# A change to a kernel

A Trainium2 kernel in raw Bass. Each change is traced through the code before it is run; then its result is given, and at the end why.

## The inputs

From the reference program:

~~~python
kernel_name = 'mk_audio_tower_d2_tok_audfeat1024_r4_2c8c79'
~~~

The reference program's inputs, by name, type and shape:

~~~text
x: float32 [16, 256, 256]
L0_attn_Wq: float32 [16, 16, 256]
L0_attn_bq: float32 [16, 16]
L0_attn_Wk: float32 [16, 16, 256]
L0_attn_bk: float32 [16, 16]
L0_attn_Wv: float32 [16, 16, 256]
L0_attn_bv: float32 [16, 16]
L0_ffn_gate_w: bfloat16 [32, 256]
L0_ffn_bias: float32 [32]
L0_ffn_W1: bfloat16 [32, 256, 128]
L0_ffn_W3: bfloat16 [32, 256, 128]
L0_ffn_W2: bfloat16 [32, 128, 256]
L0_ffn_sw1: bfloat16 [128, 256]
L0_ffn_sw3: bfloat16 [128, 256]
L0_ffn_sw2: bfloat16 [256, 128]
L1_attn_Qw: float32 [256, 256]
L1_attn_Kw: float32 [256, 256]
L1_attn_Vw: float32 [256, 256]
L1_ffn_router_w: float32 [8, 256]
L1_ffn_w1: float32 [8, 256, 1024]
L1_ffn_w2: float32 [8, 1024, 256]
~~~

## The kernel

This version passes the check below. Parts that the changes do not touch are left out, as marked.

~~~python
from contextlib import ExitStack
import concourse.bass as bass
from concourse import mybir
ALU = mybir.AluOpType
ACT = mybir.ActivationFunctionType
AX = mybir.AxisListType
F32 = mybir.dt.float32
F32R = mybir.dt.float32r
BF16 = mybir.dt.bfloat16
U32 = mybir.dt.uint32
I32 = mybir.dt.int32
P = 128
TILES = 16
D = 256
KD = D // P
TOKENS = TILES * P
HEADS, HEAD = 16, 16
GROUPS = 4
E0, K0, CAP0, I0 = 32, 4, 256, 128
# ... lines 20 to 28 left out
        self.nc, self.made, self.half = nc, {}, ""
# ... lines 30 to 36 left out
        self.made, self.half = {}, "_2"
# ... lines 38 to 41 left out
        self.par = const % 2
    def lap(self):
        return self.const // 2 if self.loop is None else self.loop + self.const // 2
    def made(self, eng, sem, per=1, n=None):
        eng.wait_ge(sem, self.t * per + (per if n is None else n))
    def before(self, eng, sem, back, per=1, n=None):
        if self.const >= back:
            eng.wait_ge(sem, (self.t - back) * per + (per if n is None else n))
        else:
            assert self.loop is None
# ... lines 52 to 57 left out
    def at(loop, const):
        def tile_at(lag):
            c = const - lag
            if loop is None and not 0 <= c < tiles:
                return None
            return Tile(loop, c)
        return tile_at
# ... lines 65 to 71 left out
def settle(eng, sem):
    eng.sem_inc(sem, 1)
def bc(ap, shape):
    return ap.to_broadcast(shape)
# ... lines 76 to 78 left out
        self.S = Sems(nc)
    def sb(self, name, shape, dt, ctx=None):
        return (ctx or self.ctx).enter_context(self.nc.sbuf_tensor(name, shape, dt))
def allocate(k):
    nc, sb = k.nc, k.sb
    k.psum = k.ctx.enter_context(nc.psum_tensor("psum", [P, 8, 512], F32))
    k.bank = [k.psum[:, i] for i in range(8)]
    k.h = sb("residual", [P, TILES, D], F32)
    k.ident = sb("ident", [P, P], F32)
    k.ident_bf = sb("ident_bf", [P, P], BF16)
    k.causal = sb("causal", [P, P], BF16)
    k.before = sb("before", [P, P], BF16)
    k.ones_bf = sb("ones_bf", [P, P], BF16)
    k.zeros = sb("zeros", [P, D], F32)
    k.nhalf = sb("nhalf", [P, 1], F32)
    k.parity = sb("parity", [P, 2], F32)
# ... lines 95 to 100 left out
    k.stats = sb("stats", [P, 2, 6], F32)
    k.agg = sb("agg", [P, 2, 2], F32)
    k.eps = sb("eps", [P, 2], F32)
    k.mv = sb("mv", [P, TILES, 2], F32)
    k.rstd = sb("rstd", [P, TILES], F32)
# ... lines 106 to 109 left out
    k.gate = sb("gate", [P, KD, E0], F32)
    k.gate_bf = sb("gate_bf", [P, KD, E0], BF16)
    k.bias = sb("bias", [P, E0], F32)
    k.router = sb("router", [P, KD, E1], F32)
    k.count0 = sb("count0", [P, 2, E0], BF16)
    k.count1 = sb("count1", [P, E1], BF16)
    k.first_ctx = ExitStack()
    k.zhi, k.zlo = (sb(n, [P, KD, TOKENS], F32R, k.first_ctx) for n in ("zhi", "zlo"))
    k.table0 = nc.dram_tensor("table0", (E0 * CAP0 + P, 2), U32).ap()
# ... lines 119 to 122 left out
def setup(k):
    nc, S, io = k.nc, k.S, k.io
    n0, n1 = (E0 * CAP0 + P) // P, (E1 * STRIDE1 + P) // P
    with ExitStack() as ctx:
# ... lines 127 to 135 left out
        def _(sp):
            def zeros(rows, sem):
                view = rows.rearrange("(c p) d -> p c d", p=P)
# ... lines 139 to 157 left out
        def _(act):
# ... lines 159 to 167 left out
        def _(pool):
            pool.memset(k.ident[:], 0.0).then_inc(S("filled"), 1)
            pool.memset(k.causal[:], 0.0).then_inc(S("filled"), 1)
            pool.memset(k.ones_bf[:], 1.0).then_inc(S("filled"), 1)
# ... lines 172 to 191 left out
        def _(dve):
# ... lines 193 to 201 left out
            dve.tensor_scalar(init0[:, :, 0], low0[:], float(TOKENS), None, ALU.add).then_inc(S("init_made"), 1)
            dve.tensor_scalar(init1[:, :, 0], low1[:], float(TOKENS), None, ALU.add).then_inc(S("init_made"), 1)
            dve.tensor_scalar(k.parity[:, 0:1], k.parity_i[:, 0:1], -1.0, 1.0, ALU.mult, ALU.add).then_inc(S("init_made"), 1)
            dve.tensor_copy(k.parity[:, 1:2], k.parity_i[:, 1:2]).then_inc(S("init_made"), 1)
# ... lines 206 to 209 left out
def token_attention(k):
    nc, S = k.nc, k.S
    with ExitStack() as ctx:
        sb = lambda n, s, d: k.sb("ta_" + n, s, d, ctx)
        bank = k.bank
        xin, xT = sb("xin", [P, 2, D], F32), sb("xT", [P, 2, KD, P], F32)
        mx, shift = sb("mx", [P, 2], F32), sb("shift", [P, 2], F32)
        probs, total, recip = sb("probs", [P, 2, P], F32), sb("total", [P, 2], F32), sb("recip", [P, 2], F32)
        pT = sb("pT", [P, 2, P], F32)
        scale = D ** -0.5
        block = ctx.enter_context(nc.Block())
        DEPTH, FIRST = 3, 6
        @block.sync
        def _(sp):
            def body(at):
                if t := at(0):
                    t.before(sp, S("ta_xT_turned"), 2)
                    sp.dma_start(xin[:, t.par], k.io["x"][t.t, ::2, :]).then_inc(S(f"ta_xin{t.par}"), 16)
            steps(sp, body, TILES, DEPTH, FIRST)
        @block.tensor
        def _(pe):
            def body(at):
                if t := at(0):
                    pe.wait_ge(S(f"ta_xin{t.par}"), t.lap() * 16 + 16)
                    t.before(pe, S("ta_xT"), 2)
                    for c in range(KD):
                        mm = pe.transpose(bank[t.par][:, c * P:(c + 1) * P], xin[:, t.par, c * P:(c + 1) * P], k.ident[:])
                    mm.then_inc(S("ta_xT_turned"), 1)
                if t := at(1):
                    t.made(pe, S("ta_xT"))
                    t.before(pe, S("ta_probs"), 2)
                    for c in range(KD):
                        mm = pe.matmul(bank[2 + t.par][:, 0:P], xT[:, t.par, c], xT[:, t.par, c], start=c == 0, stop=c == KD - 1)
                    mm.then_inc(S("ta_scores"), 1)
                if t := at(2):
                    t.made(pe, S("ta_probs"))
                    t.before(pe, S("ta_pT"), 2)
                    pe.transpose(bank[4 + t.par][:, 0:P], probs[:, t.par], k.ident[:]).then_inc(S("ta_pT_turned"), 1)
                if t := at(3):
                    t.made(pe, S("ta_pT"))
                    t.before(pe, S("ta_h"), 2)
                    pe.matmul(bank[6 + t.par][:, 0:D], pT[:, t.par], k.h[:, t.t, :], start=True, stop=True).then_inc(S("ta_out"), 1)
            steps(pe, body, TILES, DEPTH, FIRST)
        @block.scalar
        def _(act):
            act.preload_act_table(ACT.Exp)
            def body(at):
                if t := at(0):
                    t.made(act, S("ta_xT_turned"))
                    t.before(act, S("ta_scores"), 2)
                    act.copy(xT[:, t.par].rearrange("p c q -> p (c q)"), bank[t.par][:, 0:D]).then_inc(S("ta_xT"), 1)
                if t := at(1):
                    t.made(act, S("ta_shift"))
                    t.before(act, S("ta_pT_turned"), 2)
                    act.activation(probs[:, t.par], bank[2 + t.par][:, 0:P], ACT.Exp, bias=shift[:, t.par:t.par + 1],
                                   scale=scale, accum_out=total[:, t.par:t.par + 1]).then_inc(S("ta_probs"), 1)
            steps(act, body, TILES, DEPTH, FIRST)
        @block.vector
        def _(dve):
            def body(at):
                if t := at(3):
                    t.made(dve, S("ta_probs"))
                    t.before(dve, S("ta_h"), 2)
                    dve.reciprocal(recip[:, t.par:t.par + 1], total[:, t.par:t.par + 1]).then_inc(S("ta_recip"), 1)
                if t := at(1):
                    t.made(dve, S("ta_scores"))
                    t.before(dve, S("ta_shift"), 2)
                    dve.tensor_reduce(mx[:, t.par:t.par + 1], bank[2 + t.par][:, 0:P], AX.X, ALU.max).then_inc(S("ta_max"), 1)
                if t := at(3):
                    t.made(dve, S("ta_recip"))
                    t.made(dve, S("ta_out"))
                    dve.tensor_scalar(k.h[:, t.t, :], bank[6 + t.par][:, 0:D], recip[:, t.par:t.par + 1], None,
                                      ALU.mult).then_inc(S("ta_h"), 1)
                if t := at(1):
                    t.made(dve, S("ta_max"))
                    t.before(dve, S("ta_probs"), 2)
                    dve.tensor_scalar(shift[:, t.par:t.par + 1], mx[:, t.par:t.par + 1], -scale, None,
                                      ALU.mult).then_inc(S("ta_shift"), 1)
                if t := at(3):
                    t.made(dve, S("ta_h"))
                    settle(dve, S("settled_dve"))
                    dve.bn_stats(k.stats[:, t.par], k.h[:, t.t, :]).then_inc(S("ta_stats"), 1)
# ... lines 292 to 295 left out
                if t := at(3):
                    t.made(dve, S("ta_stats"))
                    settle(dve, S("settled_dve"))
                    dve.bn_aggr(k.agg[:, t.par], k.stats[:, t.par]).then_inc(S("ta_mv"), 1)
                    t.made(dve, S("ta_mv"))
                    dve.tensor_tensor(k.mv[:, t.t, :], k.agg[:, t.par], k.eps[:], ALU.add).then_inc(S("ta_ve"), 1)
            steps(dve, body, TILES, DEPTH, FIRST)
        @block.gpsimd
        def _(pool):
            with pool.Fori(0, TILES) as t:
                pool.wait_ge(S("ta_ve"), t + 1)
                pool.tensor_tensor(k.rstd[:, bass.ds(t, 1)], k.mv[:, t, 1:2], k.nhalf[:], ALU.pow)
def head_attention(k):
    nc, S = k.nc, k.S
    with ExitStack() as ctx:
        sb = lambda n, s, d: k.sb("ha_" + n, s, d, ctx)
        bank = k.bank
        z, zT = sb("z", [P, 2, D], F32), sb("zT", [P, 2, KD, P], F32)
        q = [sb(f"q{o}", [P, 2, 2, P], F32) for o in range(2)]
# ... lines 315 to 321 stand in the diff
        z2, z2T = sb("z2", [P, 2, D], F32), sb("z2T", [P, 2, KD, P], F32)
        eg, s1 = sb("eg", [P, 2, E0], F32), sb("s1", [P, 2, E0], F32)
        gate, biased = sb("gate", [P, 2, E0], F32), sb("biased", [P, 2, E0], F32)
        top, topi = sb("top", [P, 2, 8], F32), sb("topi", [P, 2, 8], U32)
        choice = sb("choice", [P, 2, K0], F32)
        onehot, picked = sb("onehot", [P, 2, K0, E0], F32), sb("picked", [P, 2, K0, E0], F32)
        ranked = sb("ranked", [P, 2, K0, E0], F32)
        chosen = sb("chosen", [P, 2, E0], BF16)
        w, wsum, wr = sb("w", [P, 2, K0], F32), sb("wsum", [P, 2, 2], F32), sb("wr", [P, 2, 1], F32)
        rank, kept = sb("rank", [P, 2, K0], F32), sb("kept", [P, 2, K0], F32)
        slot, slot2 = sb("slot", [P, 2, K0], F32), sb("slot2", [P, 2, K0], F32)
# ... lines 333 to 339 stand in the diff
        @block.tensor
        def _(pe):
# ... lines 342 to 350 stand in the diff
                rows = slice(32 * g, 32 * g + 32)
                for n in range(4):
                    mm = pe.matmul(b[:, n * P:(n + 1) * P], q[n % 2][rows, t.par, n // 2], kT[rows, t.par, n // 2],
                                   start=n == 0, stop=False, skip_group_check=True)
                mm = pe.matmul(b[:].rearrange("p (n q) -> p n q", n=4), k.ident_bf[:], bc(k.causal[:].unsqueeze(1), [P, 4, P]),
                               start=False, stop=True, skip_group_check=True)
                mm.then_inc(S("ha_scores"), 1)
            def turn_probs(t, g):
                t.made(pe, S("ha_probs"), 4, g + 1)
# ... lines 360 to 363 left out
                for n in range(4):
                    c = (4 * g + n) * P
                    mm = pe.transpose(bank[B_PT + g % 2][:, n * P:(n + 1) * P], probs[:, t.par, c:c + P], k.ident[:])
                mm.then_inc(S("ha_pT_turned"), 1)
            def weigh(t, g):
                t.made(pe, S("ha_pT"), 4, g + 1)
                if g == 0:
                    t.made(pe, S("ha_v"))
                    t.before(pe, S("ha_o"), 1)
                for n in range(4):
                    head = 8 * (n // 2) + 2 * g + n % 2
                    mm = pe.matmul(bank[B_O][:, head * (HEAD + 1):(head + 1) * (HEAD + 1)], pT[:, g, n * P:(n + 1) * P],
# ... lines 376 to 382 stand in the diff
                    turn_probs(p, 0)
# ... lines 384 to 390 stand in the diff
                if s:
# ... lines 392 to 412 stand in the diff
                                           start=d == 0, stop=d == KD - 1)
                    mm.then_inc(S("ha_q_projected"), 1)
                if s:
                    scores(s, 2)
                if p:
                    turn_probs(p, 2)
                    weigh(p, 1)
                if f:
                    f.before(pe, S("ha_v"), 1)
                    for c in range(2):
                        for d in range(KD):
                            pe.matmul(bank[B_KV][:, c * P:(c + 1) * P], wk[:, d, c * P:(c + 1) * P], zT[:, f.par, d],
                                      start=d == 0, stop=d == KD - 1)
# ... lines 426 to 452 stand in the diff
            act.preload_act_table(ACT.Exp)
            def copy_probs(t, g):
                t.made(act, S("ha_pT_turned"), 4, g + 1)
# ... lines 456 to 484 stand in the diff
                    exponentials(s, 2)
                if f:
                    f.made(act, S("ha_kv_projected"))
                    f.before(act, S("ha_scores"), 2, 4)
# ... lines 489 to 506 stand in the diff
            for par in range(2):
                dve.memset(v[:, par, :, HEAD:HEAD + 1], 1.0)
                for c in range(2):
# ... lines 510 to 527 stand in the diff
                dve.tensor_scalar(s1[:, r.par], eg[:, r.par], 1.0, None, ALU.add).then_inc(S("r0_s1"), 1)
                yield
                r.made(dve, S("r0_s1"))
                dve.reciprocal(gate[:, r.par], s1[:, r.par]).then_inc(S("r0_gate"), 1)
                yield
                r.made(dve, S("r0_gate"))
                dve.tensor_tensor(biased[:, r.par], gate[:, r.par], k.bias[:], ALU.add).then_inc(S("r0_biased"), 1)
                yield
                r.made(dve, S("r0_biased"))
                settle(dve, S("settled_dve"))
                dve.max(top[:, r.par], biased[:, r.par]).then_inc(S("r0_top"), 1)
                yield
                r.made(dve, S("r0_top"))
                settle(dve, S("settled_dve"))
                dve.max_index(topi[:, r.par], top[:, r.par], biased[:, r.par]).then_inc(S("r0_topi"), 1)
                yield
                r.made(dve, S("r0_topi"))
                dve.tensor_copy(choice[:, r.par], topi[:, r.par, 0:K0]).then_inc(S("r0_choice"), 1)
                yield
                r.made(dve, S("r0_choice"))
                dve.tensor_tensor(onehot[:, r.par], bc(k.iota_e[:].unsqueeze(1), [P, K0, E0]),
                                  bc(choice[:, r.par].unsqueeze(2), [P, K0, E0]), ALU.is_equal).then_inc(S("r0_onehot"), 1)
                yield
                r.made(dve, S("r0_onehot"))
                with nc.allow_low_precision("counts of 0 and 1"):
                    dve.tensor_reduce(chosen[:, r.par], onehot[:, r.par].rearrange("p n e -> p e n"), AX.X,
                                      ALU.add).then_inc(S("r0_chosen"), 1)
                yield
            def weights(w_):
                par = w_.par
                w_.made(dve, S("r0_ranks"))
                dve.tensor_tensor(ranked[:, par], onehot[:, par],
                                  bc(bank[B_Q][:, 2 * E0 + D:3 * E0 + D].unsqueeze(1), [P, K0, E0]), ALU.mult
                                  ).then_inc(S("r0_ranked"), 1)
                dve.tensor_tensor(picked[:, par], onehot[:, par], bc(gate[:, par].unsqueeze(1), [P, K0, E0]), ALU.mult
                                  ).then_inc(S("r0_picked"), 1)
                dve.tensor_tensor(k.count0[:, 1 - par], k.count0[:, par], chosen[:, par], ALU.add).then_inc(S("r0_counted"), 1)
                yield
                w_.made(dve, S("r0_ranked"))
                dve.tensor_reduce(rank[:, par], ranked[:, par], AX.X, ALU.add).then_inc(S("r0_rank"), 1)
                w_.made(dve, S("r0_picked"))
                dve.tensor_reduce(w[:, par], picked[:, par], AX.X, ALU.add).then_inc(S("r0_w"), 1)
                yield
                w_.made(dve, S("r0_rank"))
                dve.tensor_scalar(kept[:, par], rank[:, par], float(CAP0), None, ALU.is_lt).then_inc(S("r0_kept"), 1)
                dve.scalar_tensor_tensor(slot[:, par], choice[:, par], float(CAP0), rank[:, par], ALU.mult, ALU.add
                                         ).then_inc(S("r0_slot"), 1)
                w_.made(dve, S("r0_w"))
                dve.tensor_reduce(wsum[:, par, 0:1], w[:, par], AX.X, ALU.add).then_inc(S("r0_wsum"), 1)
                yield
                w_.made(dve, S("r0_slot"))
                w_.made(dve, S("r0_kept"))
                dve.scalar_tensor_tensor(slot2[:, par], slot[:, par], k.trash0[:, 0:1], kept[:, par], ALU.subtract,
                                         ALU.mult).then_inc(S("r0_slot2"), 1)
                w_.made(dve, S("r0_wsum"))
                dve.tensor_scalar(wsum[:, par, 1:2], wsum[:, par, 0:1], 1e-12, None, ALU.max).then_inc(S("r0_clipped"), 1)
                yield
                w_.made(dve, S("r0_slot2"))
                if w_.const >= 2:
                    dve.wait_ge(S(f"r0_scattered{par}"), w_.lap() * 16 * K0)
                dve.tensor_scalar(to[:, par], slot2[:, par], k.trash0[:, 0:1], None, ALU.add).then_inc(S("r0_to"), 1)
                w_.made(dve, S("r0_clipped"))
                dve.reciprocal(wr[:, par], wsum[:, par, 1:2]).then_inc(S("r0_wr"), 1)
                dve.tensor_copy(pay[:, par, :, 0], bc(k.ids[:, bass.ds(w_.t, 1)], [P, K0])).then_inc(S("r0_pay"), 1)
                yield
                w_.made(dve, S("r0_wr"))
# ... lines 594 to 690 stand in the diff
            for par in range(2):
                sp.wait_ge(S(f"r0_stored{par}"), 16 * TILES // 2)
def first_mixture(k):
    nc, S = k.nc, k.S
    TURN, SC = 4, CAP0 // P
    SG = 512 // P
    with ExitStack() as ctx:
        sb = lambda n, s, d: k.sb("m0_" + n, s, d, ctx)
        bank = k.bank
# ... lines 700 to 710 left out
        xh, xl = sb("xh", [P, 2, KD, CAP0], F32R), sb("xl", [P, 2, KD, CAP0], F32R)
        sg, hf = sb("sg", [P, 2, CAP0], F32), sb("hf", [P, 2, CAP0], F32)
        hh, hl = sb("hh", [P, 2, CAP0], F32R), sb("hl", [P, 2, CAP0], F32R)
# ... lines 714 to 721 left out
        def _(sp):
# ... lines 723 to 727 left out
            def weights(e, u):
                sp.dma_start(raw[:, u], k.io["moe0"][e]).then_inc(S(f"m0_raw{u}"), 16)
# ... lines 730 to 751 left out
        def _(pool):
            pool.wait_ge(S("m0_listed"), 2)
            count = pool.value_load(turns[0:1, 0:1], min_val=1, max_val=E0 // TURN)
            def gather(v, u):
                for c in range(SC):
                    pool.indirect_dma_start(out=x[:, u, c, :], out_offset=None, in_=k.z0,
                                            in_offset=bass.IndirectOffsetOnAxis(ap=slots[:, v, c, 0:1], axis=0)
# ... lines 759 to 785 left out
        def _(pe):
            pe.matmul(bank[B_C][:, 0:E0], k.ones_bf[:], k.count0[:, 0], start=True, stop=True).then_inc(S("m0_counted"), 1)
# ... lines 788 to 841 left out
        def _(act):
# ... lines 843 to 850 left out
            with act.Fori(0, count) as i:
                for pair in range(TURN // 2):
# ... lines 853 to 859 left out
                    for m, u, v in both:
                        act.wait_ge(S("m0_y"), m + 1)
                        act.wait_ge(S(f"m0_slots{v}"), i * 16 + 16)
                        for c in range(SC):
                            act.activation(yw[:, v, c], bank[B_Y + u][:, c * D:(c + 1) * D], ACT.Copy,
                                           scale=slots[:, v, c, 1:2].bitcast(F32)).then_inc(S("m0_y_weighted"), 1)
        @block.vector
        def _(dve):
# ... lines 868 to 929 left out
def last_attention(k):
    nc, S = k.nc, k.S
    with ExitStack() as ctx:
        sb = lambda n, s, d: k.sb("la_" + n, s, d, ctx)
        bank = k.bank
# ... lines 935 to 937 left out
        mx, shift = sb("mx", [P, 2], F32), sb("shift", [P, 2], F32)
        probs, total, recip = sb("probs", [P, 2, P], F32), sb("total", [P, 2], F32), sb("recip", [P, 2], F32)
# ... lines 940 to 947 left out
        chosen, both = sb("chosen", [P, 2, E1], BF16), sb("both", [P, E1], BF16)
# ... lines 949 to 951 left out
        to, pay = sb("to", [P, 2, K1], U32), sb("pay", [P, 2, K1, 2], U32)
        B_ZT, B_QK, B_V, B_S, B_PT, B_O, B_Z3T, B_R = range(8)
        LOGITS, RANKS = slice(0, 2 * E1), slice(2 * E1, 4 * E1)
        DEPTH, FIRST = 5, 8
        scale = D ** -0.5
# ... lines 957 to 960 left out
        def _(sp):
            def body(at):
                if a := at(0):
                    a.before(sp, S("la_added"), 2)
                    sp.dma_start(ac[:, a.par], k.acc[bass.ts(a.t, P), :]).then_inc(S(f"la_ac{a.par}"), 16)
                if r := at(4):
                    r.made(sp, S("la_z3"))
                    sp.dma_start(k.z1[bass.ts(r.t, P), :], z3[:, r.par]).then_inc(S(f"la_stored{r.par}"), 16)
                    r.made(sp, S("la_base"))
                    sp.dma_start(k.out[bass.ts(r.t, P), :], base[:, r.par]).then_inc(S(f"la_out{r.par}"), 16)
# ... lines 971 to 975 left out
        def _(pe):
            def body(at):
                f, s, p, r, w_ = (at(n) for n in range(1, 6))
# ... lines 979 to 1037 left out
        def _(act):
# ... lines 1039 to 1065 left out
        def _(dve):
            dve.memset(k.count1[:], 0.0).then_inc(S("la_set"), 1)
            dve.wait_ge(S("la_set"), 1)
            def norm(t, tag, stats, agg):
                t.made(dve, S(f"la_{tag}"))
                settle(dve, S("settled_dve"))
                dve.bn_stats(stats[:, t.par], k.h[:, t.t, :]).then_inc(S(f"la_{tag}_stats"), 1)
                yield
                t.made(dve, S(f"la_{tag}_stats"))
                settle(dve, S("settled_dve"))
                dve.bn_aggr(agg[:, t.par], stats[:, t.par]).then_inc(S(f"la_{tag}_mv"), 1)
                yield
                t.made(dve, S(f"la_{tag}_mv"))
                dve.tensor_tensor(k.mv[:, t.t, :], agg[:, t.par], k.eps[:], ALU.add
                                  ).then_inc(S(f"la_{tag}_ve"), 1)
                yield
            def route(rr):
# ... lines 1083 to 1113 left out
            def weights(ww):
# ... lines 1115 to 1148 left out
            def body(at):
                a, f, s, p, r, w_ = (at(n) for n in range(6))
                rr, ww = pair(r), pair(w_)
                small = weights(ww) if ww else iter(())
# ... lines 1153 to 1213 left out
        def _(pool):
            def body(at):
                a, p, r, ww = at(0), at(3), at(4), pair(at(5))
                if r:
                    r.made(pool, S("la_z3"))
                    if r.const >= 2:
                        pool.wait_ge(S(f"la_out{r.par}"), r.lap() * 16)
                    pool.tensor_tensor(base[:, r.par], k.h[:, r.t, :], z3[:, r.par], ALU.add).then_inc(S("la_base"), 1)
                for t, tag, made in ((a, "added", "a"), (p, "h", "h")):
                    if t:
                        t.made(pool, S(f"la_{tag}_ve"))
                        pool.tensor_tensor(k.rstd[:, bass.ds(t.t, 1)], k.mv[:, t.t, 1:2], k.nhalf[:], ALU.pow
                                           ).then_inc(S(f"la_{made}_rstd"), 1)
                if ww:
                    ww.made(pool, S("r1_to"))
                    ww.made(pool, S("r1_pay"), 2)
                    settle(pool, S("settled_pool"))
                    for t in range(2):
                        for n in range(K1):
                            pool.indirect_dma_start(out=k.table1, out_offset=bass.IndirectOffsetOnAxis(ap=to[:, t, n:n + 1], axis=0),
                                                    in_=pay[:, t, n, :], in_offset=None, bounds_check=E1 * STRIDE1 - 1,
                                                    oob_is_err=False).then_inc(S("r1_scattered"), 16)
            steps(pool, body, TILES, DEPTH, FIRST)
            pool.wait_ge(S("r1_scattered"), 16 * K1 * TILES)
def second_mixture(k):
    nc, S = k.nc, k.S
# ... lines 1240 to 1244 left out
    with ExitStack() as ctx:
        sb = lambda n, s, d: k.sb("m1_" + n, s, d, ctx)
        bank = k.bank
# ... lines 1248 to 1260 left out
        DEPTH, FIRST = 1, 2
# ... lines 1262 to 1268 left out
        def _(sp):
            def body(at):
                if x_ := at(0):
                    x_.before(sp, S("m1_w1_lo"), 1)
                    sp.dma_start(raw[0][:], k.io["w1"][x_.t]).then_inc(S("m1_raw1"), 16)
                    if x_.const >= 2:
                        sp.wait_ge(S("m1_added"), (x_.t - 1) * ALL)
                    sp.dma_start(slots[:, x_.par], table_rows[x_.t]).then_inc(S(f"m1_slots{x_.par}"), 16)
                    x_.before(sp, S("m1_w2_lo"), 1)
                    sp.dma_start(raw[1][:], k.io["w2"][x_.t]).then_inc(S("m1_raw2"), 16)
            steps(sp, body, E1, DEPTH, FIRST)
        @block.gpsimd
        def _(pool):
            def body(at):
                x_, c_ = at(0), at(1)
                if x_:
                    pool.wait_ge(S(f"m1_slots{x_.par}"), x_.lap() * 16 + 16)
                    x_.before(pool, S("m1_x_turned"), 2, ROUNDS)
                    settle(pool, S("settled_pool"))
                    for c in range(SC):
                        n = rows(c)
                        pool.indirect_dma_start(out=x[0:n, x_.par, c, :], out_offset=None, in_=k.z1,
                                                in_offset=bass.IndirectOffsetOnAxis(ap=slots[0:n, x_.par, c, 0:1], axis=0)
                                                ).then_inc(S(f"m1_x{x_.par}"), 16)
                if c_:
                    for c in range(SC):
                        n = rows(c)
                        c_.made(pool, S("m1_y_weighted"), SC, c + 1)
                        if c == 0:
                            c_.before(pool, S("m1_added"), 1, ALL)
                        settle(pool, S("settled_pool"))
                        pool.indirect_dma_start(out=k.out, out_offset=bass.IndirectOffsetOnAxis(ap=slots[0:n, c_.par, c, 0:1], axis=0),
                                                in_=yw[0:n, c, :], in_offset=None, compute_op=ALU.add
                                                ).then_inc(S("m1_added"), 16)
# ... lines 1303 to 1351 left out
            def body(at):
                x_, c_ = at(0), at(1)
                if c_:
                    hidden(c_)
                for c in range(SC):
                    if c_:
                        output(c_, c)
                    if x_ and c < ROUNDS:
                        turn(x_, c)
# ... lines 1361 to 1408 left out
            def body(at):
                x_, c_ = at(0), at(1)
                if c_:
                    for f in range(FC1):
                        c_.made(dve, S("m1_hh"), FC1, f + 1)
                        dve.tensor_tensor(hl[:, f], hf[:, f % 2], hh[:, f].bitcast(F32), ALU.subtract
                                          ).then_inc(S("m1_hl"), 1)
                        if f == 1:
                            lower(c_, 2)
                for c in range(SC):
                    if c == 0 and x_:
                        lower(x_, 1)
                    if c_:
                        weigh(c_, c)
                    if x_ and c < ROUNDS:
                        x_.made(dve, S("m1_xh"), ROUNDS, c + 1)
                        (to, held), (part, _) = turned(c, xl, c % 2), turned(c, xh, c % 2)
                        dve.tensor_tensor(to, held, part.bitcast(F32), ALU.subtract).then_inc(S("m1_xl"), 1)
# ... lines 1427 to 1472 left out
~~~

## The check

Each version is built for the chip and then run in the instruction-level simulator with its race detector on. The run must end, and the outputs must be finite and agree with the reference within bounds. A version can fail by a data race, a semaphore race, a deadlock, NaN or inf, wrong values, a read of memory that it has not written, or a refusal by the build. The simulator fills memory that was never written with NaN and refuses most reads of bytes that still belong to an earlier tile.

## Change 1, to the kernel above

~~~diff
--- before.py
+++ after.py
@@ -315,7 +315,7 @@
         kT = sb("kT", [P, 2, 2, P], F32)
         v = sb("v", [P, 2, HEADS, HEAD + 1], F32)
         bqm = sb("bqm", [P, 2, 2], F32)
-        mx = sb("mx", [P, 2, HEADS], F32)
+        mx, shift = sb("mx", [P, 2, HEADS], F32), sb("shift", [P, 2, HEADS], F32)
         probs = sb("probs", [P, 2, HEADS * P], F32)
         pT = sb("pT", [P, GROUPS, 4 * P], F32)
         recip, o = sb("recip", [P, 2, HEADS, 1], F32), sb("o", [P, 2, D], F32)
@@ -333,7 +333,7 @@
         to = sb("to", [P, 2, K0], U32)
         pay = sb("pay", [P, 2, K0, 2], U32)
         B_ZT, B_Q, B_S, B_PT, B_O, B_KV = 0, 1, 2, 4, 6, 7
-        DEPTH, FIRST = 4, 6
+        DEPTH, FIRST = 5, 8
         scale = HEAD ** -0.5
         wq, wk, wv = (k.wqkv[:, n] for n in range(3))
         block = ctx.enter_context(nc.Block())
@@ -342,9 +342,9 @@
             def scores(t, g):
                 b = bank[B_S + g % 2]
                 if g >= 2:
-                    t.made(pe, S("ha_centred"), 4, g - 1)
+                    t.made(pe, S("ha_probs"), 4, g - 1)
                 else:
-                    t.before(pe, S("ha_centred"), 1, 4, g + 3)
+                    t.before(pe, S("ha_probs"), 1, 4, g + 3)
                 if g == 0:
                     t.made(pe, S("ha_q"), 2)
                     t.made(pe, S("ha_k"), 2)
@@ -376,7 +376,7 @@
                                    v[:, t.par, head], start=True, stop=True)
                 mm.then_inc(S("ha_out"), 1)
             def body(at):
-                f, s, p, r, w_ = (at(n) for n in range(5))
+                e, f, s, p, r, c_ = (at(n) for n in range(6))
                 if s:
                     scores(s, 0)
                 if p:
@@ -384,7 +384,8 @@
                 if f:
                     f.made(pe, S("ha_z"))
                     f.before(pe, S("ha_zT"), 1)
-                    f.before(pe, S("r0_hi"), 4)
+                    if c_:
+                        c_.made(pe, S("r0_hi"))
                     for c in range(KD):
                         mm = pe.transpose(bank[B_ZT][:, c * P:(c + 1) * P], z[:, f.par, c * P:(c + 1) * P], k.ident[:])
                     mm.then_inc(S("ha_zT_turned"), 1)
@@ -392,21 +393,11 @@
                     scores(s, 1)
                 if p:
                     turn_probs(p, 1)
-                if r:
-                    r.made(pe, S("r0_z2"))
-                    r.before(pe, S("r0_hi"), 1)
-                    if f:
-                        f.made(pe, S("ha_zT"))
-                    for c in range(KD):
-                        mm = pe.transpose(bank[B_ZT][:, c * P:(c + 1) * P], z2[:, r.par, c * P:(c + 1) * P], k.ident[:])
-                    mm.then_inc(S("r0_z2T_turned"), 1)
-                if p:
                     weigh(p, 0)
                 if f:
                     f.made(pe, S("ha_zT"))
-                    f.before(pe, S("ha_q"), 1, 2)
-                    if w_:
-                        w_.made(pe, S("r0_ranked"))
+                    if c_:
+                        c_.made(pe, S("r0_eg"))
                     for c in range(2):
                         for d in range(KD):
                             mm = pe.matmul(bank[B_Q][:, c * P:(c + 1) * P], wq[:, d, c * P:(c + 1) * P], zT[:, f.par, d],
@@ -426,27 +417,37 @@
                     for d in range(KD):
                         mm = pe.matmul(bank[B_KV][:, D:2 * D], zT[:, f.par, d], wv[:, d], start=d == 0, stop=d == KD - 1)
                     mm.then_inc(S("ha_kv_projected"), 1)
-                if r:
-                    r.made(pe, S("r0_z2T"))
-                    if w_:
-                        w_.made(pe, S("r0_ranked"))
+                if c_:
+                    c_.made(pe, S("r0_chosen"))
+                    c_.before(pe, S("r0_counted"), 1)
                     if f:
                         f.made(pe, S("ha_q"), 2)
-                    for d in range(KD):
-                        mm = pe.matmul(bank[B_Q][:, D:D + E0], z2T[:, r.par, d], k.gate[:, d], start=d == 0, stop=d == KD - 1)
-                    mm.then_inc(S("r0_logits"), 1)
+                    pe.matmul(bank[B_Q][:, 2 * E0 + D:3 * E0 + D], k.before[:], chosen[:, c_.par], start=True, stop=False)
+                    pe.matmul(bank[B_Q][:, 2 * E0 + D:3 * E0 + D], k.ones_bf[:], k.count0[:, c_.par],
+                              start=False, stop=True).then_inc(S("r0_ranks"), 1)
                 if s:
                     scores(s, 3)
                 if p:
                     turn_probs(p, 3)
                     weigh(p, 2)
+                if r:
+                    r.made(pe, S("r0_z2"))
+                    if f:
+                        f.made(pe, S("ha_zT"))
+                    for c in range(KD):
+                        mm = pe.transpose(bank[B_ZT][:, c * P:(c + 1) * P], z2[:, r.par, c * P:(c + 1) * P], k.ident[:])
+                    mm.then_inc(S("r0_z2T_turned"), 1)
+                if p:
                     weigh(p, 3)
                 if r:
-                    r.made(pe, S("r0_chosen"))
-                    r.before(pe, S("r0_counted"), 1)
-                    pe.matmul(bank[B_Q][:, 2 * E0 + D:3 * E0 + D], k.before[:], chosen[:, r.par], start=True, stop=False)
-                    pe.matmul(bank[B_Q][:, 2 * E0 + D:3 * E0 + D], k.ones_bf[:], k.count0[:, r.par],
-                              start=False, stop=True).then_inc(S("r0_ranks"), 1)
+                    r.made(pe, S("r0_z2T"))
+                    if f:
+                        f.made(pe, S("ha_q"), 2)
+                    if c_:
+                        c_.made(pe, S("r0_ranked"))
+                    for d in range(KD):
+                        mm = pe.matmul(bank[B_Q][:, D:D + E0], z2T[:, r.par, d], k.gate[:, d], start=d == 0, stop=d == KD - 1)
+                    mm.then_inc(S("r0_logits"), 1)
             steps(pe, body, TILES, DEPTH, FIRST)
         @block.scalar
         def _(act):
@@ -456,29 +457,27 @@
                 t.before(act, S("ha_out"), 1, 4, g + 1)
                 act.copy(pT[:, g], bank[B_PT + g % 2][:]).then_inc(S("ha_pT"), 1)
             def exponentials(t, g):
-                c = slice(4 * g * P, 4 * (g + 1) * P)
-                t.made(act, S("ha_centred"), 4, g + 1)
-                act.activation(probs[:, t.par, c], probs[:, t.par, c], ACT.Exp, scale=scale).then_inc(S("ha_probs"), 1)
-            def body(at):
-                f, s, p, r = (at(n) for n in range(4))
+                t.made(act, S("ha_shift"), 4, g + 1)
+                t.before(act, S("ha_pT_turned"), 2, 4, g + 1)
+                for n in range(4):
+                    c = 4 * g + n
+                    e_ = act.activation(probs[:, t.par, c * P:(c + 1) * P], bank[B_S + g % 2][:, n * P:(n + 1) * P], ACT.Exp,
+                                        bias=shift[:, t.par, c:c + 1], scale=scale)
+                e_.then_inc(S("ha_probs"), 1)
+            def body(at):
+                e, f, s, p, r, c_ = (at(n) for n in range(6))
                 if p:
                     copy_probs(p, 0)
-                if s:
-                    exponentials(s, 0)
                 if f:
                     f.made(act, S("ha_zT_turned"))
                     f.before(act, S("ha_kv_projected"), 2)
                     act.copy(zT[:, f.par].rearrange("p c q -> p (c q)"), bank[B_ZT][:, 0:D]).then_inc(S("ha_zT"), 1)
+                if s:
+                    exponentials(s, 0)
                 if p:
                     copy_probs(p, 1)
                 if s:
                     exponentials(s, 1)
-                if r:
-                    r.made(act, S("r0_z2T_turned"))
-                    r.before(act, S("r0_lo"), 2)
-                    act.copy(z2T[:, r.par].rearrange("p c q -> p (c q)"), bank[B_ZT][:, 0:D]).then_inc(S("r0_z2T"), 1)
-                    act.copy(k.zhi[:, :, bass.ts(r.t, P)], bank[B_ZT][:, 0:D].rearrange("p (c q) -> p c q", c=KD)
-                             ).then_inc(S("r0_hi"), 1)
                 if p:
                     copy_probs(p, 2)
                 if s:
@@ -489,18 +488,23 @@
                     for c in range(2):
                         act.activation(kT[:, f.par, c], bank[B_KV][:, c * P:(c + 1) * P], ACT.Identity,
                                        bias=k.bqk[:, 1, c:c + 1]).then_inc(S("ha_k"), 1)
+                    f.before(act, S("ha_out"), 2, 4)
+                    act.copy(v[:, f.par, :, 0:HEAD], bank[B_KV][:, D:2 * D].rearrange("p (h e) -> p h e", h=HEADS)
+                             ).then_inc(S("ha_v"), 1)
+                if p:
+                    copy_probs(p, 3)
+                if r:
+                    r.made(act, S("r0_z2T_turned"))
+                    r.before(act, S("r0_lo"), 2)
+                    act.copy(z2T[:, r.par].rearrange("p c q -> p (c q)"), bank[B_ZT][:, 0:D]).then_inc(S("r0_z2T"), 1)
+                    act.copy(k.zhi[:, :, bass.ts(r.t, P)], bank[B_ZT][:, 0:D].rearrange("p (c q) -> p c q", c=KD)
+                             ).then_inc(S("r0_hi"), 1)
+                if s:
+                    exponentials(s, 3)
                 if r:
                     r.made(act, S("r0_logits"))
                     r.before(act, S("r0_s1"), 2)
                     act.activation(eg[:, r.par], bank[B_Q][:, D:D + E0], ACT.Exp, scale=-1.0).then_inc(S("r0_eg"), 1)
-                if p:
-                    copy_probs(p, 3)
-                if s:
-                    exponentials(s, 3)
-                if f:
-                    f.before(act, S("ha_out"), 2, 4)
-                    act.copy(v[:, f.par, :, 0:HEAD], bank[B_KV][:, D:2 * D].rearrange("p (h e) -> p h e", h=HEADS)
-                             ).then_inc(S("ha_v"), 1)
             steps(act, body, TILES, DEPTH, FIRST)
         @block.vector
         def _(dve):
@@ -510,18 +514,16 @@
                     dve.tensor_scalar(bqm[:, par, c:c + 1], k.bqk[:, 0, c:c + 1], k.parity[:, par:par + 1], None, ALU.mult)
             dve.memset(k.count0[:, 0], 0.0).then_inc(S("ha_set"), 1)
             dve.wait_ge(S("ha_set"), 1)
-            def centre(t, g):
-                c = 4 * g
-                view = bank[B_S + g % 2][:].rearrange("p (n q) -> p n q", n=4)
+            def shifts(t, g):
+                c = slice(4 * g, 4 * g + 4)
                 t.made(dve, S("ha_scores"), 4, g + 1)
-                t.before(dve, S("ha_centred"), 2, 4, g + 1)
-                dve.tensor_reduce(mx[:, t.par, c:c + 4], view, AX.X, ALU.max).then_inc(S("ha_max"), 1)
+                t.before(dve, S("ha_shift"), 2, 4, g + 1)
+                dve.tensor_reduce(mx[:, t.par, c], bank[B_S + g % 2][:].rearrange("p (n q) -> p n q", n=4), AX.X, ALU.max
+                                  ).then_inc(S("ha_max"), 1)
                 yield
                 t.made(dve, S("ha_max"), 4, g + 1)
-                t.before(dve, S("ha_pT_turned"), 2, 4, g + 1)
-                dve.tensor_tensor(probs[:, t.par, c * P:(c + 4) * P].rearrange("p (n q) -> p n q", n=4), view,
-                                  bc(mx[:, t.par, c:c + 4].unsqueeze(2), [P, 4, P]), ALU.subtract
-                                  ).then_inc(S("ha_centred"), 1)
+                t.before(dve, S("ha_probs"), 2, 4, g + 1)
+                dve.tensor_scalar(shift[:, t.par, c], mx[:, t.par, c], -scale, None, ALU.mult).then_inc(S("ha_shift"), 1)
                 yield
             def route(r):
                 r.made(dve, S("r0_eg"))
@@ -594,97 +596,113 @@
                 dve.scalar_tensor_tensor(pay[:, par, :, 1].bitcast(F32), w[:, par], wr[:, par], kept[:, par], ALU.mult,
                                          ALU.mult).then_inc(S("r0_pay"), 1)
                 yield
-            def body(at):
-                f, s, p, r, w_ = (at(n) for n in range(5))
-                small = iter(())
+            def norm(p):
+                par = p.par
+                view = bank[B_O][:, 0:HEADS * (HEAD + 1)].rearrange("p (h e) -> p h e", h=HEADS)
+                p.made(dve, S("ha_out"), 4)
+                dve.reciprocal(recip[:, par], view[:, :, HEAD:HEAD + 1]).then_inc(S("ha_recip"), 1)
+                yield
+                p.made(dve, S("ha_recip"))
+                dve.tensor_tensor(o[:, par].rearrange("p (h e) -> p h e", h=HEADS), view[:, :, 0:HEAD],
+                                  bc(recip[:, par], [P, HEADS, HEAD]), ALU.mult).then_inc(S("ha_o"), 1)
+                yield
+                p.made(dve, S("ha_o"))
+                p.made(dve, S("ha_bv"))
+                dve.tensor_tensor(k.h[:, p.t, :], k.h[:, p.t, :], o[:, par], ALU.add).then_inc(S("ha_h"), 1)
+                yield
+                p.made(dve, S("ha_h"))
+                settle(dve, S("settled_dve"))
+                dve.bn_stats(k.stats[:, par], k.h[:, p.t, :]).then_inc(S("ha_stats"), 1)
+                yield
+                p.made(dve, S("ha_stats"))
+                settle(dve, S("settled_dve"))
+                dve.bn_aggr(k.agg[:, par], k.stats[:, par]).then_inc(S("ha_mv"), 1)
+                yield
+                p.made(dve, S("ha_mv"))
+                dve.tensor_tensor(k.mv[:, p.t, :], k.agg[:, par], k.eps[:], ALU.add).then_inc(S("ha_ve"), 1)
+                yield
+            def body(at):
+                e, f, s, p, r, c_ = (at(n) for n in range(6))
+                norming = norm(r) if r else iter(())
+                routing = route(c_) if c_ else iter(())
+                weighing = weights(c_) if c_ else iter(())
+                shifting = [shifts(s, g) if s else iter(()) for g in range(4)]
+                next(norming, None)
+                if e:
+                    e.before(dve, S("ha_zT_turned"), 2)
+                    dve.tensor_scalar(z[:, e.par], k.h[:, e.t, :], k.mv[:, e.t, 0:1], k.rstd[:, bass.ds(e.t, 1)],
+                                      ALU.subtract, ALU.mult).then_inc(S("ha_z"), 1)
+                next(norming, None)
+                next(routing, None)
+                next(shifting[0], None)
+                next(norming, None)
+                next(shifting[0], None)
+                next(routing, None)
+                next(norming, None)
+                next(routing, None)
+                next(norming, None)
+                next(routing, None)
+                next(norming, None)
+                next(shifting[1], None)
+                next(routing, None)
+                next(shifting[1], None)
                 if f:
-                    f.before(dve, S("ha_zT_turned"), 2)
-                    dve.tensor_scalar(z[:, f.par], k.h[:, f.t, :], k.mv[:, f.t, 0:1], k.rstd[:, bass.ds(f.t, 1)],
-                                      ALU.subtract, ALU.mult).then_inc(S("ha_z"), 1)
+                    f.made(dve, S("ha_q_projected"))
+                    f.before(dve, S("ha_scores"), 2, 4)
+                    for o_ in range(2):
+                        dve.scalar_tensor_tensor(q[o_][:, f.par], bank[B_Q][:, 0:D].rearrange("p (c q) -> p c q", c=2),
+                                                 k.parity[:, o_:o_ + 1],
+                                                 bc(bqm[:, o_].unsqueeze(2), [P, 2, P]), ALU.mult, ALU.add
+                                                 ).then_inc(S("ha_q"), 1)
+                        next(routing, None)
                 if r:
                     r.made(dve, S("ha_rstd"))
                     if r.const >= 2:
                         dve.wait_ge(S(f"r0_stored{r.par}"), r.lap() * 16)
                     dve.tensor_scalar(z2[:, r.par], k.h[:, r.t, :], k.mv[:, r.t, 0:1], k.rstd[:, bass.ds(r.t, 1)],
                                       ALU.subtract, ALU.mult).then_inc(S("r0_z2"), 1)
-                if w_:
-                    small = weights(w_)
-                for g in range(4):
-                    if s:
-                        for _ in centre(s, g):
-                            next(small, None)
-                            next(small, None)
-                    elif g < 2:
-                        for _ in range(4):
-                            next(small, None)
-                    if g == 1:
-                        for _ in small:
-                            pass
-                        if f:
-                            f.made(dve, S("ha_q_projected"))
-                            f.before(dve, S("ha_scores"), 2, 4)
-                            for o_ in range(2):
-                                dve.scalar_tensor_tensor(q[o_][:, f.par], bank[B_Q][:, 0:D].rearrange("p (c q) -> p c q", c=2),
-                                                         k.parity[:, o_:o_ + 1],
-                                                         bc(bqm[:, o_].unsqueeze(2), [P, 2, P]), ALU.mult, ALU.add
-                                                         ).then_inc(S("ha_q"), 1)
-                        if r:
-                            r.made(dve, S("r0_hi"))
-                            dve.tensor_tensor(k.zlo[:, :, bass.ts(r.t, P)], z2T[:, r.par],
-                                              k.zhi[:, :, bass.ts(r.t, P)].bitcast(F32), ALU.subtract
-                                              ).then_inc(S("r0_lo"), 1)
-                    if g == 2 and r:
-                        small = route(r)
-                for _ in small:
+                for _ in routing:
                     pass
-                if p:
-                    norm(p)
-            def norm(p):
-                par = p.par
-                view = bank[B_O][:, 0:HEADS * (HEAD + 1)].rearrange("p (h e) -> p h e", h=HEADS)
-                p.made(dve, S("ha_out"), 4)
-                dve.reciprocal(recip[:, par], view[:, :, HEAD:HEAD + 1]).then_inc(S("ha_recip"), 1)
-                p.made(dve, S("ha_recip"))
-                dve.tensor_tensor(o[:, par].rearrange("p (h e) -> p h e", h=HEADS), view[:, :, 0:HEAD],
-                                  bc(recip[:, par], [P, HEADS, HEAD]), ALU.mult).then_inc(S("ha_o"), 1)
-                p.made(dve, S("ha_o"))
-                p.made(dve, S("ha_bv"))
-                dve.tensor_tensor(k.h[:, p.t, :], k.h[:, p.t, :], o[:, par], ALU.add).then_inc(S("ha_h"), 1)
-                p.made(dve, S("ha_h"))
-                settle(dve, S("settled_dve"))
-                dve.bn_stats(k.stats[:, par], k.h[:, p.t, :]).then_inc(S("ha_stats"), 1)
-                p.made(dve, S("ha_stats"))
-                settle(dve, S("settled_dve"))
-                dve.bn_aggr(k.agg[:, par], k.stats[:, par]).then_inc(S("ha_mv"), 1)
-                p.made(dve, S("ha_mv"))
-                dve.tensor_tensor(k.mv[:, p.t, :], k.agg[:, par], k.eps[:], ALU.add).then_inc(S("ha_ve"), 1)
+                for _ in shifting[2]:
+                    pass
+                next(weighing, None)
+                next(weighing, None)
+                for _ in shifting[3]:
+                    next(weighing, None)
+                for _ in weighing:
+                    pass
+                if r:
+                    r.made(dve, S("r0_hi"))
+                    dve.tensor_tensor(k.zlo[:, :, bass.ts(r.t, P)], z2T[:, r.par],
+                                      k.zhi[:, :, bass.ts(r.t, P)].bitcast(F32), ALU.subtract
+                                      ).then_inc(S("r0_lo"), 1)
             steps(dve, body, TILES, DEPTH, FIRST)
         @block.gpsimd
         def _(pool):
             def body(at):
-                f, p, w_ = at(0), at(2), at(4)
+                f, r, c_ = at(1), at(4), at(5)
                 if f:
                     f.made(pool, S("ha_z"))
                     pool.tensor_tensor(k.h[:, f.t, :], k.h[:, f.t, :], k.bv[:], ALU.add).then_inc(S("ha_bv"), 1)
-                if w_:
-                    w_.made(pool, S("r0_to"))
-                    w_.made(pool, S("r0_pay"), 2)
+                if r:
+                    r.made(pool, S("ha_ve"))
+                    pool.tensor_tensor(k.rstd[:, bass.ds(r.t, 1)], k.mv[:, r.t, 1:2], k.nhalf[:], ALU.pow
+                                       ).then_inc(S("ha_rstd"), 1)
+                if c_:
+                    c_.made(pool, S("r0_to"))
+                    c_.made(pool, S("r0_pay"), 2)
                     settle(pool, S("settled_pool"))
                     for n in range(K0):
-                        pool.indirect_dma_start(out=k.table0, out_offset=bass.IndirectOffsetOnAxis(ap=to[:, w_.par, n:n + 1], axis=0),
-                                                in_=pay[:, w_.par, n, :], in_offset=None, bounds_check=E0 * CAP0 - 1,
-                                                oob_is_err=False).then_inc(S(f"r0_scattered{w_.par}"), 16)
-                if p:
-                    p.made(pool, S("ha_ve"))
-                    pool.tensor_tensor(k.rstd[:, bass.ds(p.t, 1)], k.mv[:, p.t, 1:2], k.nhalf[:], ALU.pow
-                                       ).then_inc(S("ha_rstd"), 1)
+                        pool.indirect_dma_start(out=k.table0, out_offset=bass.IndirectOffsetOnAxis(ap=to[:, c_.par, n:n + 1], axis=0),
+                                                in_=pay[:, c_.par, n, :], in_offset=None, bounds_check=E0 * CAP0 - 1,
+                                                oob_is_err=False).then_inc(S(f"r0_scattered{c_.par}"), 16)
             steps(pool, body, TILES, DEPTH, FIRST)
             for par in range(2):
                 pool.wait_ge(S(f"r0_scattered{par}"), 16 * K0 * TILES // 2)
         @block.sync
         def _(sp):
             def body(at):
-                if r := at(3):
+                if r := at(4):
                     r.made(sp, S("r0_z2"))
                     sp.dma_start(k.z0[bass.ts(r.t, P), :], z2[:, r.par]).then_inc(S(f"r0_stored{r.par}"), 16)
             steps(sp, body, TILES, DEPTH, FIRST)
~~~

### Trace

1. The hunks in order.
- Allocation: adds `shift` `[P, 2, HEADS]` F32, 128 B per partition.
- `DEPTH, FIRST` goes from 4, 6 to 5, 8; the lags become e, f, s, p, r, c_ = 0..5.
- PE `scores`: waits on `ha_probs` where it waited on `ha_centred`, banks 2 and 3.
- PE body: the z transpose, q projection, ranks, z2 transpose and logits move or change waits (banks 0 and 1: `r0_hi`, `r0_eg`, `r0_chosen`, `r0_ranked`, `ha_q`).
- ACT `exponentials`: four activations from PSUM with a per-head bias.
- ACT body: zT, z2T, v and eg are reordered (banks 0, 1, 7; `ha_v`, `ha_pT`).
- DVE `shifts` replaces `centre`.
- DVE `norm` becomes a generator run one trip later, interleaved with routing and shifts.
- Pool and SP: lags move to 1, 4, 5 and 4.

2. Lags by hand. Trip i holds e=i, f=i-1, s=i-2, p=i-3, r=i-4, c_=i-5. Trip 3 is e=3, f=2, s=1, p=0, with r and c_ absent. A middle trip 10 is 10, 9, 8, 7, 6, 5. Trip 20 holds c_=15 only.

3. Score banks. Does PE overwrite bank 2 or 3 before both readers finish? `scores(t, 2)` waits for `ha_probs` at 4t+1. That exponential waited for `ha_shift`, which follows `ha_max`, the DVE read. For g 0 and 1 the counts are 4(t-1)+3 and 4(t-1)+4, the previous exponentials on the same bank. Both readers are covered.

4. New bias. `shift[:, t.par, c:c + 1]` is `[P, 1]` in SBUF, written as `-scale * mx` under `ha_shift`, and the exponential waits `t.made(act, S("ha_shift"), 4, g + 1)`. Its reuse waits for `ha_probs` two tiles back. Only the last of the four activations increments; the Trainium skill's PSUM page describes ScalarE's queue as strict FIFO, and in any case the engine's in-order stream puts the four before that count. The operand is legal and written first.

5. Removed `f.before(pe, S("ha_q"), 1, 2)`. Can the q projection of tile 1 in trip 2 overwrite bank 1 while DVE reads tile 0? `scores(s, 0)`, earlier in that trip with s=0, does `t.made(pe, S("ha_q"), 2)`, a count of 2, for tile 0. That wait replaces the removed one.

6. Bank 1's other users. The projection waits for `r0_eg` of c_. Ranks wait for `r0_chosen`, downstream of `r0_eg`, and for `ha_q`. Logits wait for `r0_ranked`. In trip 20, with f absent, `r0_chosen` still covers the ACT read. At bank 0 the f transpose waits for c_'s `r0_hi`, the second ACT read of the preceding z2 transpose, and the z2 transpose waits for `ha_zT`. No unordered pair appears here.

7. DVE generators. `norm` has six yields and the body calls `next(norming, None)` six times, so `ha_ve` is issued. `z2` then waits for `ha_rstd`, which Pool issues after `ha_ve` and ahead of its c_ work. PE's `weigh(p, 0)` waits for `ha_o` of the tile before, issued early in the same DVE trip. The weights start only after `routing` is drained, and PE issues ranks before `scores(s, 3)`. The DVE-PE chain advances.

8. ACT body, v moved. The old order was `copy_probs(p, 3)`, `exponentials(s, 3)`, then the v copy. The new order is k, `f.before(act, S("ha_out"), 2, 4)`, the v copy, and only then `copy_probs(p, 3)`. Which tile does the wait name? `before` gives (t - 2)*4 + 4. With f=i-1, tile f-2 is i-3, which is p of the same trip.

9. Who supplies that count? `ha_out` rises once per `weigh`, four per tile. The fourth for p is in `weigh(p, 3)`, which begins with `t.made(pe, S("ha_pT"), 4, g + 1)`, so it needs `ha_pT` at 4p+4. `ha_pT` rises once per `copy_probs`, and the fourth rise for p is `copy_probs(p, 3)`, on ACT behind the v copy.

10. By numbers.
- Trip 1: f=0, so `self.const >= back` is false and there is no wait.
- Trip 2: f=1, no wait.
- Trip 3: f=2, p=0. ACT has issued `copy_probs(0, 0..2)`, so `ha_pT` can reach 3. ACT then waits for `ha_out` >= (2-2)*4+4 = 4.
- PE can pass `weigh(0, 0..2)`, leaving `ha_out` at 3. `weigh(0, 3)` waits for `ha_pT` >= 4, whose only remaining source stands behind ACT's wait.

Could another order on ACT let the copy pass? The wait sits in ACT's own stream before the copy, so the copy is never issued. Does any other line raise `ha_out` or `ha_pT` in the printed attention code? None does; the hidden lines 360 to 363 belong to `turn_probs`. Could p be absent when the wait applies? Trip 3 has tile 0 as p. The cycle is closed.

11. The k copy before it, `f.before(act, S("ha_scores"), 2, 4)`, names tile 0's scores, issued in trip 2, so it passes. The exponentials before it in trip 3, groups 0 to 2 of tile 1, have their shifts: DVE reaches `shifting[2]` after q, with no r or c_ work to hold it. `kv_projected` is issued by PE before `weigh(0, 2)`. ACT therefore does reach the wait.

12. Remaining places. Pool's `bv` add waits for `ha_z`, and DVE's residual add waits for `ha_bv`. SP's lag of 4 matches z2, and z2's reuse waits for `r0_stored`. The 128 B allocation is small; a full space total cannot be formed from the printed lines.

13. Weighing. The forecast is a hang in trip 3 on every schedule: ACT waits for `ha_out` 4, PE for `ha_pT` 4, and each is produced behind the other's wait. No race was found in the trips before it.

Verdict before the run: it deadlocks (chance of passing: 3 in 100).

### Result

The version deadlocked.

~~~text
DeadlockException: Deadlock detected!
simulate(): machine quiescent with 33 timeline(s) still parked — deadlock:
  core 0 I-1798: parked on SemWait { wait: SyncWait { sync_type: semaphore, id: 142, ant_name: Some("ha_out"), wait_mode: sem_ge_imm, wait_value: Some(4), wait_reg: None }, receive_overhead_ns: 8 }
  core 0 I-2369: parked on SemWait { wait: SyncWait { sync_type: semaphore, id: 142, ant_name: Some("ha_out"), wait_mode: sem_ge_imm, wait_value: Some(4), wait_reg: None }, receive_overhead_ns: 7 }
  core 0 I-3404: parked on SemWait { wait: SyncWait { sync_type: semaphore, id: 163, ant_name: Some("ha_ve"), wait_mode: sem_ge_imm, wait_value: Some(1), wait_reg: None }, receive_overhead_ns: 35 }
[cut]
~~~

## Trying a fix

Steps 8 to 10 found this fault: `ha_out` at wait value 4 is ACT's wait before the v copy in trip 3. The second `ha_out` 4 and `ha_ve` 1 fit DVE's `norm(0)` and Pool, held downstream. The message names no engines and is cut.

~~~diff
--- before.py
+++ after.py
@@ -489,9 +489,10 @@
                         act.activation(kT[:, f.par, c], bank[B_KV][:, c * P:(c + 1) * P], ACT.Identity,
                                        bias=k.bqk[:, 1, c:c + 1]).then_inc(S("ha_k"), 1)
+                if p:
+                    copy_probs(p, 3)
+                if f:
                     f.before(act, S("ha_out"), 2, 4)
                     act.copy(v[:, f.par, :, 0:HEAD], bank[B_KV][:, D:2 * D].rearrange("p (h e) -> p h e", h=HEADS)
                              ).then_inc(S("ha_v"), 1)
-                if p:
-                    copy_probs(p, 3)
                 if r:
                     r.made(act, S("r0_z2T_turned"))
~~~

With `copy_probs(p, 3)` first, `ha_pT` reaches 4p+4, so `weigh(p, 3)` can supply the `ha_out` count. Before it PE needs only `r0_z2` and `ha_zT` for the z2 transpose, and neither depends on the v copy. The wait still protects the buffer of v, and the next kv projection still waits for `ha_v`. No count or space changes. The remaining risk is a race or second cycle in trips 4 onward, which the deadlock kept from running. Chance of passing: 88 in 100.

The patched version passed the check.

The pass confirms that putting `copy_probs(p, 3)` ahead of the v copy's wait cures the deadlock, and that no second cycle or race showed in the later trips; the patched version was not run on a chip. The wait on `ha_out` stays. The patch gives up one part of the reordering, the v copy ahead of `copy_probs(p, 3)`, while that copy still precedes the z2T copy and `exponentials(s, 3)`.

## Why change 1 failed

The rule comes from the code: each engine runs its own stream in order and meets the others through semaphores, so a wait placed ahead of the work that its count depends on never ends. Before the change, `copy_probs(p, 3)` stood ahead of the v copy and its wait. The cycle is in the program's waits, so a chip would hang too (not run).

The trace in hindsight. The forecast before the run was right. Steps 8 to 10 decided it: step 8 turned the lag into the tile of the same trip, step 9 named both producers, and step 10 gave the first trip in which the wait applies. Step 8 rests on the printed `before`, the lags and the order of ACT's body, and step 9 on printed increments. Step 10 set aside the hidden lines 360 to 363 as part of `turn_probs`, which their place supports. The closings in steps 3 to 7 and 12 fit the patched version's pass, in which those lines are unchanged; the simulator pass settles nothing about the chip.

To carry over. When a copy with a reuse wait is moved earlier in one engine's software-pipelined body, turn the wait's lag into the tile handled in the same trip, and check that no producer of the awaited count depends on work queued later on that same engine.
